# A change to a kernel

A Trainium2 kernel in Tile for eight cores. Each change is traced through the code before it is run; then its result is given, and at the end why.

## The inputs

From the reference program:

~~~python
kernel_name = 'mk_metaformer_d1_conv_nhwc768_r4_23c597'
~~~

The reference program's inputs, by name, type and shape, before any split over the cores:

~~~text
x: bfloat16 [2, 48, 48, 192]
L0_conv_registers: bfloat16 [16, 192]
L0_conv_qkv_w: bfloat16 [576, 192]
L0_conv_qkv_b: bfloat16 [576]
L0_conv_out_w: bfloat16 [192, 192]
L0_conv_out_b: bfloat16 [192]
L0_ffn_gate_w: bfloat16 [16, 192]
L0_ffn_w1: bfloat16 [16, 512, 192]
L0_ffn_w2: bfloat16 [16, 192, 512]
L0_ffn_w3: bfloat16 [16, 512, 192]
L0_ffn_sw1: bfloat16 [1024, 192]
L0_ffn_sw2: bfloat16 [192, 1024]
L0_ffn_sw3: bfloat16 [1024, 192]
~~~

## The kernel

This version passes the check below.

~~~python
import numpy as np
import ml_dtypes
import concourse.bass as bass
import concourse.tile as tile
from concourse import mybir
from concourse.kernels.custom_comms.mesh import tile_mesh_allgather_device
BF = mybir.dt.bfloat16
F16 = mybir.dt.float16
F32 = mybir.dt.float32
I32 = mybir.dt.int32
U32 = mybir.dt.uint32
U16 = mybir.dt.uint16
ACT = mybir.ActivationFunctionType
ALU = mybir.AluOpType
AX = mybir.AxisListType
PSUM = bass.MemoryType.PSUM
DRAM = bass.MemoryType.DRAM
CS = [0, 7, 14, 21, 28, 35, 41]
QR = [(0, 10), (4, 17), (11, 24), (18, 31), (25, 38), (32, 44), (38, 48)]
QOFF = [0, 120, 276, 432, 588, 744, 888]
NEG = -1.0e30
GC = [0, 10, 20, 30, 38, 48]
TS = [120, 120, 120, 96, 120]
TB = [0, 120, 240, 360, 456, 576]
CAP = 128
def input_shard_spec():
    return {}
def _consts():
    b = np.zeros((32, 1008), np.float32)
    for t in range(7):
        q0, q1 = QR[t]
        nq = q1 - q0
        blk = np.zeros((32, 12, nq), np.float32)
        for r in range(12):
            blk[r, r, :] = 1.0
        for i in range(7):
            kc = CS[t] + i
            for q in range(q0, q1):
                s = min(max(q - 3, 0), 41)
                ok = s <= kc <= s + 6 and not (t == 5 and kc == 41)
                blk[12 + i, :, q - q0] = 0.0 if ok else NEG
        b[:, QOFF[t]:QOFF[t] + 12 * nq] = blk.reshape(32, -1)
    mb = np.tile(b, (4, 1))
    mk = np.zeros((8, 32, 18, 7), np.float32)
    for p in range(8):
        for r in range(12):
            fq = 12 * p + r
            img, pos = divmod(fq, 48)
            s = min(max(pos - 3, 0), 41)
            for f in range(18):
                fk = 12 * p - 3 + f
                ok = 0 <= fk < 96 and fk // 48 == img and s <= fk % 48 <= s + 6
                mk[p, r, f, :] = 0.0 if ok else NEG
        for i in range(7):
            mk[p, 12 + i, :, i] = 1.0
        mk[p, 19] = 1.0
    mk = np.tile(mk.reshape(8, 32, 126), (1, 4, 1)).reshape(8 * 128, 126)
    ident = np.eye(128, dtype=np.float32)
    ir = np.zeros((128, 2, 192), np.float32)
    ir[:, 0, 0:128] = np.eye(128)
    for p in range(64, 128):
        ir[p, 1, 64 + p] = 1.0
    tri = np.triu(np.ones((128, 128), np.float32), 1)
    ones = np.ones((128, 128), np.float32)
    row = np.arange(128)
    cm = np.zeros((128, 4, 32), np.float32)
    cmk = np.zeros((128, 4, 16), np.float32)
    for j in range(4):
        cm[(row // 16) % 4 == j, j, :] = 1.0
        cmk[row // 32 == j, j, :] = 1.0
    cst = np.concatenate([ident, ir.reshape(128, 384), tri, ones, cm.reshape(128, 128), cmk.reshape(128, 64)], 1)
    bf = lambda a: np.ascontiguousarray(a).astype(ml_dtypes.bfloat16)
    return bf(mb), bf(mk), bf(cst)
def kernel(tc, ins, outs):
    nc = tc.nc
    v, s, g, pe, sp = nc.vector, nc.scalar, nc.gpsimd, nc.tensor, nc.sync
    x = ins["x"].rearrange("b h w d -> (b h w) d")
    qkv_w, qkv_b = ins["L0_conv_qkv_w"], ins["L0_conv_qkv_b"]
    regs, out_w, out_b = ins["L0_conv_registers"], ins["L0_conv_out_w"], ins["L0_conv_out_b"]
    gate_w = ins["L0_ffn_gate_w"]
    w1 = ins["L0_ffn_w1"].rearrange("e i d -> (e i) d")
    w3 = ins["L0_ffn_w3"].rearrange("e i d -> (e i) d")
    w2 = ins["L0_ffn_w2"].rearrange("e d i -> (e d) i")
    sw1, sw3, sw2 = ins["L0_ffn_sw1"], ins["L0_ffn_sw3"], ins["L0_ffn_sw2"]
    out = outs[0].rearrange("b h w d -> (b h w) d")
    mb_np, mk_np, cst_np = _consts()
    mb_d, mk_d, cst_d = (nc.inline_tensor(mb_np, name="c_mb"), nc.inline_tensor(mk_np, name="c_mk"),
                         nc.inline_tensor(cst_np, name="c_cst"))
    from contextlib import ExitStack
    with ExitStack() as es:
        W = es.enter_context(tc.sbuf_pool(name="wts", bufs=1))
        D = es.enter_context(tc.tile_pool(name="dr", bufs=1, space=DRAM))
        R = es.enter_context(tc.sbuf_pool(name="rot", bufs=2))
        P = es.enter_context(tc.tile_pool(name="ps", bufs=1, space=PSUM))
        ea = es.enter_context(ExitStack())
        A = ea.enter_context(tc.sbuf_pool(name="att", bufs=1, reuse_waits="tile"))
        pid = nc.partition_id()
        top = (12 * pid - 3 * ((pid + 7) >> 3)) * 48
        bot = (12 * pid + 12 - 3 * ((pid + 1) >> 3)) * 48
        top = top.with_bounds(min_val=0, max_val=4608 - 144)
        bot = bot.with_bounds(min_val=0, max_val=4608 - 144)
        own = pid * 576
        NB = {"s": 4, "m": 1, "o": 3}
        def ps(name, tag, dt=F32, n=512):
            return P.tile([128, n], dt, name=name, tag=tag, bufs=NB[tag])
        PEO = mybir.EngineType.PE
        es.enter_context(tc.manual_schedule(engines={mybir.EngineType.SP}))
        man = es.enter_context(ExitStack())
        pass
        s.preload_act_table_set("natural_log_exp_and_others")
        xh = A.tile([108, 8, 192], BF, name="xh")
        s.dma_start(out=xh[18:90], in_=x[bass.ds(own, 576), :].rearrange("(p t) d -> p t d", t=8))
        def tr(dst, src):
            o = dst if len(dst.shape) == 3 else dst.rearrange("p (a f) -> p a f", a=1)
            sp.dma_start_transpose(out=o, in_=src)
        wq = A.tile([128, 2, 576], BF, name="wq")
        sp.dma_start(out=xh[0:18], in_=x[bass.ds(top, 144), :].rearrange("(p t) d -> p t d", t=8))
        sp.dma_start(out=xh[90:108], in_=x[bass.ds(bot, 144), :].rearrange("(p t) d -> p t d", t=8))
        tr(wq[:, 0, :], qkv_w[:, 0:128])
        tr(wq[:, 1, :], qkv_w[:, 64:192])
        cst = W.tile([128, 960], BF, name="cst")
        ident = cst[:, 0:128]
        ires = cst[:, 128:512].rearrange("p (a d) -> p a d", a=2)
        tri = cst[:, 512:640]
        ones = cst[:, 640:768]
        cm = cst[:, 768:896].rearrange("p (j e) -> p j e", j=4)
        cmk = cst[:, 896:960].rearrange("p (j e) -> p j e", j=4)
        g.dma_start(out=wq[96:97, 0, :], in_=qkv_b.rearrange("(a n) -> a n", a=1))
        g.dma_start(out=cst[:], in_=cst_d[:, :])
        mk = A.tile([128, 126], BF, name="mk")
        g.dma_start(out=mk[:], in_=mk_d[bass.ds(pid * 128, 128), :])
        mb = A.tile([128, 1008], BF, name="mb")
        g.dma_start(out=mb[:], in_=mb_d[:, :])
        rg = A.tile([128, 2, 16], BF, name="rg")
        tr(rg[:, 0, :], regs[:, 0:128])
        tr(rg[:, 1, :], regs[:, 64:192])
        gw = W.tile([128, 2, 16], BF, name="gw")
        xr = A.tile([128, 2, 576], BF, name="xr")
        wo = A.tile([96, 2, 192], BF, name="wo")
        s.dma_start(out=wo[:], in_=out_w.rearrange("(a p) d -> p a d", a=2))
        tr(xr[:, 0, :], x[bass.ds(own, 576), 0:128])
        tr(xr[:, 1, :], x[bass.ds(own, 576), 64:192])
        tr(gw[:, 0, :], gate_w[:, 0:128])
        tr(gw[:, 1, :], gate_w[:, 64:192])
        sw1t = W.tile([128, 2, 1024], BF, name="sw1t")
        sw3t = W.tile([128, 2, 1024], BF, name="sw3t")
        sw2t = W.tile([128, 8, 192], BF, name="sw2t")
        for a, c0 in ((0, 0), (1, 64)):
            tr(sw1t[:, a, :], sw1[:, c0:c0 + 128])
            tr(sw3t[:, a, :], sw3[:, c0:c0 + 128])
        tr(sw2t[:], sw2[:, :])
        w1t, w3t, w2t = [], [], []
        def ld_w(c):
            t1 = W.tile([128, 2, 2048], BF, name=f"w1t{c}")
            t3 = W.tile([128, 2, 2048], BF, name=f"w3t{c}")
            t2 = W.tile([128, 4, 768], BF, name=f"w2t{c}")
            for a, c0 in ((0, 0), (1, 64)):
                tr(t1[:, a, :], w1[c * 2048:(c + 1) * 2048, c0:c0 + 128])
                tr(t3[:, a, :], w3[c * 2048:(c + 1) * 2048, c0:c0 + 128])
            tr(t2[:], w2[c * 768:(c + 1) * 768, :])
            w1t.append(t1)
            w3t.append(t3)
            w2t.append(t2)
        ld_w(0)
        ld_w(1)
        ld_w(2)
        eps1 = W.tile([128, 2], F32, name="eps1")
        v.memset(eps1[:, 0:1], 1e-6)
        v.memset(eps1[:, 1:2], 1e-5)
        mhalf = W.tile([128, 1], F32, name="mhalf")
        v.memset(mhalf[:], -0.5)
        xn = A.tile([108, 8, 320], BF, name="xn")
        xnv = xn[:].rearrange("p t (a w) -> p t a w", a=2)
        v.memset(xn[:, :, 96:160], 0.0)
        v.memset(xn[:, :, 96:97], 1.0)
        wqk = A.tile([128, 2, 24, 32], BF, name="wqk")
        g.memset(wqk[:], 0.0)
        vv = A.tile([126, 7, 12, 32], BF, name="vv")
        g.memset(vv[:, :, :, 16:32], 1.0)
        kreg = A.tile([128, 4, 128], BF, name="kreg")
        g.memset(kreg[:], 0.0)
        vreg = A.tile([128, 3, 128], BF, name="vreg")
        g.memset(vreg[:], 0.0)
        rgp = A.tile([128, 2, 8, 16], BF, name="rgp")
        g.memset(rgp[:], 0.0)
        mt = [A.tile([128, 384], BF, name=f"mt{i}") for i in range(2)]
        for m_ in mt:
            g.memset(m_[:], 1.0)
        wop = A.tile([96, 2, 12, 32], BF, name="wop")
        g.memset(wop[:], 0.0)
        xn2 = W.tile([128, 5, 320], BF, name="xn2")
        xn2v = xn2[:].rearrange("p t (a w) -> p t a w", a=2)
        g.memset(xn2[:, :, 96:160], 0.0)
        io16 = W.tile([128, 16], F32, name="io16")
        g.iota(io16[:], pattern=[[1, 16]], base=0, channel_multiplier=0, allow_small_or_imprecise_dtypes=True)
        slid = W.tile([128, 16], F32, name="slid")
        g.iota(slid[:], pattern=[[128, 16]], base=0, channel_multiplier=1, allow_small_or_imprecise_dtypes=True)
        iob = W.tile([1, 16], BF, name="iob")
        g.iota(iob[:], pattern=[[128, 16]], base=0, channel_multiplier=0, allow_small_or_imprecise_dtypes=True)
        lim = W.tile([128, 16], F32, name="lim")
        g.iota(lim[:], pattern=[[128, 16]], base=128, channel_multiplier=0, allow_small_or_imprecise_dtypes=True)
        iot = W.tile([128, 576], F16, name="iot")
        g.iota(iot[:], pattern=[[1, 576]], base=0, channel_multiplier=0, allow_small_or_imprecise_dtypes=True)
        meta = xn2[:, :, 256:264].bitcast(F32)
        for i in range(5):
            g.iota(meta[:, i, 0:1], pattern=[[0, 1]], base=TB[i], channel_multiplier=1, allow_small_or_imprecise_dtypes=True)
        zt = A.tile([128, 2112], BF, name="zt")
        g.memset(zt[:], 0.0)
        xs = D.tile([2048, 264], U16, name="xs")
        st = A.tile([108, 8, 6], F32, name="st")
        mv = A.tile([108, 8, 2], F32, name="mv")
        rs = A.tile([108, 8], F32, name="rs")
        for t in range(8):
            v.bn_stats(out=st[:, t, :], in_=xh[:, t, :])
        for t in range(8):
            v.bn_aggr(out=mv[:, t, :], in_=st[:, t, :])
        s.activation(out=rs[:], in_=mv[:, :, 1], func=ACT.Ln, bias=eps1[0:108, 0:1])
        s.activation(out=rs[:], in_=rs[:], func=ACT.Exp, scale=-0.5)
        nb = A.tile([108, 8], F32, name="nb")
        v.scalar_tensor_tensor(out=nb[:], in0=mv[:, :, 0], scalar=-1.0, in1=rs[:], op0=ALU.mult, op1=ALU.mult)
        for t in range(8):
            o, i = xnv[:, t, :, 0:96], xh[:, t, :].rearrange("p (a d) -> p a d", a=2)
            if t in (5, 6, 7):
                s.activation(out=o, in_=i, func=ACT.Identity, scale=rs[:, t:t + 1], bias=nb[:, t:t + 1])
            else:
                v.tensor_scalar(out=o, in0=i, scalar1=mv[:, t, 0:1], scalar2=rs[:, t:t + 1], op0=ALU.subtract, op1=ALU.mult)
        wz = A.tile([128, 512], BF, name="wz")
        v.memset(wz[:], 0.0)
        def warm(n):
            for _ in range(n):
                pw = ps("pw", "m")
                pe.matmul(pw[:], lhsT=wz[:, 0:128], rhs=wz[:], start=True, stop=True)
        warm(27)
        v.tensor_copy(wqk[32:64, 1, :, 0:16], wq[32:64, 1, 0:384].rearrange("p (h e) -> p h e", e=16))
        v.tensor_copy(wqk[64:128, 1, :, 0:16], wq[64:128, 1, 0:384].rearrange("p (h e) -> p h e", e=16))
        v.tensor_copy(wqk[0:97, 0, :, 0:16], wq[0:97, 0, 0:384].rearrange("p (h e) -> p h e", e=16))
        xf = A.tile([128, 2, 864], BF, name="xf")
        xk = A.tile([128, 2, 7, 126], BF, name="xk")
        pts = [ps(f"xt{a}", "s", BF, 1024) for a in range(2)]
        for t in range(8):
            for a in range(2):
                pe.transpose(pts[a][:, t * 108:(t + 1) * 108], xn[:, t, a * 128:(a + 1) * 128] if a == 0 else xn[:, t, 128:256],
                             ident[0:108, 0:108])
        warm(6)
        for a in range(2):
            o = xf[:, a, :].rearrange("p (q t) -> p q t", t=8)
            i = pts[a][:, 0:864].rearrange("p (t q) -> p q t", t=8)
            (v.tensor_copy if a == 0 else s.copy)(o, i)
        for a in range(2):
            f = xf[:, a, :].rearrange("p (f c) -> p f c", c=48)
            eng = (v, s)[a]
            cp = v.tensor_copy
            v.tensor_copy(xk[:, a, 0:6, :].rearrange("p t (f c) -> p t f c", c=7), f[:, :, 0:42].rearrange("p f (t c) -> p t f c", c=7))
            cp(xk[:, a, 6, :].rearrange("p (f c) -> p f c", c=7), f[:, :, 41:48])
        qT = A.tile([128, 3, 576], BF, name="qT")
        kT = A.tile([128, 3, 7, 126], BF, name="kT")
        ne = 0
        def ev(o, i):
            nonlocal ne
            ne += 1
            (v.tensor_copy if ne % 2 else s.copy)(o, i)
        def wl(a, h0):
            return wqk[:, a, h0:h0 + 4, :].rearrange("p h e -> p (h e)")
        def do_q(gg, h):
            pq = ps("pq", "o")
            for a in range(2):
                pe.matmul(pq[:, 0:288], lhsT=wl(a, gg * 4), rhs=xf[:, a, 144 + h * 288:144 + h * 288 + 288],
                          start=(a == 0), stop=(a == 1))
            ev(qT[:, gg, h * 288:(h + 1) * 288], pq[:, 0:288])
        def do_k(gg, t0, t1):
            pk = ps("pk", "o")
            n = (t1 - t0) * 126
            for a in range(2):
                pe.matmul(pk[:, 0:n], lhsT=wl(a, 12 + gg * 4), rhs=xk[:, a, t0:t1, :].rearrange("p t n -> p (t n)"),
                          start=(a == 0), stop=(a == 1))
            ev(kT[:, gg, t0:t1, :].rearrange("p t n -> p (t n)"), pk[:, 0:n])
        def do_v(t):
            pv = ps("pv", "o")
            for a in range(2):
                pe.matmul(pv[0:126, 0:192], lhsT=xk[:, a, t, :], rhs=wq[:, a, 384:576], start=(a == 0), stop=(a == 1))
            v.tensor_copy(vv[:, t, :, 0:16], pv[0:126, 0:192].rearrange("p (h e) -> p h e", e=16))
        preg = A.tile([128, 2, 576], BF, name="preg")
        g.memset(preg[64:128, 1, :], 0.0)
        def do_kreg():
            v.memset(rg[96:97, 0, :], 1.0)
            pr = ps("pr", "m")
            for gg in range(3):
                for a in range(2):
                    pe.matmul(pr[:, gg * 16:gg * 16 + 16], lhsT=wl(a, 12 + gg * 4), rhs=rg[:, a, :],
                              start=(a == 0), stop=(a == 1))
            kv = kreg[:].rearrange("p a b -> p (a b)")
            for gg in range(3):
                v.tensor_tensor(out=kv[:, gg * 192:gg * 192 + 64].rearrange("p (j r) -> p j r", j=4),
                                in0=pr[:, gg * 16:gg * 16 + 16].unsqueeze(1).broadcast_to([128, 4, 16]), in1=cmk, op=ALU.mult)
        def do_vreg():
            for lo, hi, a in ((0, 97, 0), (32, 64, 1), (64, 128, 1)):
                g.tensor_copy(rgp[lo:hi, a, :, :], rg[lo:hi, a, :].unsqueeze(1).broadcast_to([hi - lo, 8, 16]))
            pr2 = ps("pr2", "m")
            for a in range(2):
                pe.matmul(pr2[:, 0:192], lhsT=rgp[:, a, :, :].rearrange("p j r -> p (j r)"), rhs=wq[:, a, 384:576],
                          start=(a == 0), stop=(a == 1))
            for gg in range(3):
                q = slice(64, 128) if gg == 1 else slice(0, 64)
                o = vreg[q, gg, :].rearrange("p (j e) -> p j e", j=4)
                v.tensor_tensor(out=o[:, :, 0:16], in0=pr2[q, gg * 64:gg * 64 + 64].rearrange("p (j e) -> p j e", j=4),
                                in1=cm[q, :, 0:16], op=ALU.mult)
                g.tensor_copy(o[:, :, 16:32], cm[q, :, 16:32])
        def do_sreg(pr_, h):
            p2 = ps("p2", "o")
            m = 128 if pr_ == 0 else 64
            ks = (0, 1) if pr_ == 0 else (3,)
            for sl_ in ks:
                gg = 2 if sl_ == 3 else sl_
                pe.matmul(p2[0:m, 0:288], lhsT=kreg[:, sl_, 0:m], rhs=qT[:, gg, h * 288:(h + 1) * 288],
                          start=(sl_ == ks[0]), stop=(sl_ == ks[-1]))
            s.activation(out=preg[0:m, pr_, h * 288:(h + 1) * 288], in_=p2[0:m, 0:288], func=ACT.Exp, scale=0.25)
        woT = W.tile([128, 3, 192], BF, name="woT")
        def do_wo():
            g.tensor_copy(wop[:, :, :, 0:16], wo[:].rearrange("p a (h e) -> p a h e", e=16))
            po = ps("po", "m", BF, 1024)
            for gg in range(3):
                for a in range(2):
                    pe.transpose(po[:, gg * 192 + a * 96:gg * 192 + a * 96 + 96],
                                 wop[:, a, gg * 4:gg * 4 + 4, :].rearrange("p h e -> p (h e)"), ident[0:96, 0:96])
            v.tensor_copy(woT[:].rearrange("p g d -> p (g d)"), po[:, 0:576])
            g.dma_start(out=woT[16:17, 0, :], in_=out_b.rearrange("(a n) -> a n", a=1))
        oT = [W.tile([128, 384], BF, name=f"oT{a}") for a in range(5)]
        rr = W.tile([128, 5, 12], F32, name="rr")
        obank, closed = {}, {}
        def after(b, a):
            tc.add_manual_dep(b.ins, a.ins.name,
                              mybir.DependencyInfo(mybir.DependencyClass.NoSync, mybir.DependencyReason.DATA),
                              reason="order")
        qv = qT[:].rearrange("p g (r c) -> p g r c", c=48)
        prv = preg[:].rearrange("p g (r c) -> p g r c", c=48)
        shuf = [16 + i % 16 for i in range(32)]
        def open_q(a):
            ob = ps("ob", "o")
            obank[a] = ob
            w, n = GC[a + 1] - GC[a], TS[a]
            for gg in range(3):
                pe.matmul(ob[:, gg * n:(gg + 1) * n].rearrange("p (r c) -> p r c", c=w), lhsT=vreg[:, gg, :],
                          rhs=prv[:, gg // 2, :, GC[a]:GC[a + 1]], start=(gg == 0), stop=False, skip_group_check=True)
            if 3 * n % 32:
                pe.matmul(ob[:, 3 * n:3 * n + 24], lhsT=vreg[:, 0, :], rhs=preg[:, 0, 0:24], start=False, stop=False,
                          skip_group_check=True)
        def close_q(a):
            ob = obank[a]
            nb = (3 * TS[a] + 31) // 32
            n = nb * 32
            b3 = lambda t_: t_.rearrange("p (b r) -> p b r", r=32)
            d = R.tile([128, 384], F32, name="d", tag="d")
            v.transpose(out=d[:, 0:n], in_=ob[:, 0:n])
            v.reciprocal(rr[:, a, 0:nb], b3(d[:, 0:n])[:, :, 16])
            m_ = mt[a % 2]
            v.tensor_tensor(out=b3(m_[:, 0:n])[:, :, 0:16], in0=b3(d[:, 0:n])[:, :, 0:16],
                            in1=rr[:, a, 0:nb].unsqueeze(2).broadcast_to([128, nb, 16]), op=ALU.mult)
            closed[a] = v.transpose(out=oT[a][:, 0:n], in_=m_[:, 0:n])
        pbuf, lastexp = {}, {}
        def scores(t, pair):
            q0, q1 = QR[t]
            nq = q1 - q0
            n = 12 * nq
            js = (0, 1) if pair == 0 else (2, 3)
            sb = {j: ps("sc", "s") for j in js}
            for j in js:
                sl = slice(32 * j, 32 * j + 32)
                pe.matmul(sb[j][0:126, 0:3 * n].rearrange("p (g n) -> p g n", g=3), lhsT=mk[sl, :],
                          rhs=mb[sl, QOFF[t]:QOFF[t] + n].unsqueeze(1).broadcast_to([32, 3, n]), start=True, stop=False,
                          skip_group_check=True, tile_position=(32 * j, 0))
            for gg in range(3):
                for j in js:
                    sl = slice(32 * j, 32 * j + 32)
                    pe.matmul(sb[j][0:126, gg * n:(gg + 1) * n].rearrange("p (r c) -> p r c", c=nq),
                              lhsT=kT[sl, gg, t, :], rhs=qv[sl, gg, :, q0:q1], start=False, stop=(gg == 2),
                              skip_group_check=True, tile_position=(32 * j, 0))
            for j in js:
                p = R.tile([126, 468], BF, name="p", tag="p", bufs=10)
                lastexp[0] = s.activation(out=p[:, 0:3 * n], in_=sb[j][0:126, 0:3 * n], func=ACT.Exp, scale=0.25)
                pbuf[t, j] = p
        last = {0: 1, 1: 3, 2: 4, 3: 5, 4: 6}
        def av(t):
            q0, q1 = QR[t]
            nq = q1 - q0
            n = 12 * nq
            ov = [(a, max(q0, GC[a]), min(q1, GC[a + 1])) for a in range(5)]
            ov = [(a, c0, c1) for a, c0, c1 in ov if c0 < c1]
            for a, c0, c1 in ov:
                if a not in obank:
                    open_q(a)
            for a, c0, c1 in ov:
                w, m = GC[a + 1] - GC[a], TS[a]
                for gg in range(3):
                    for j in range(4):
                        pe.matmul(obank[a][32 * j:32 * j + 32, gg * m:(gg + 1) * m]
                                  .rearrange("p (r c) -> p r c", c=w)[:, :, c0 - GC[a]:c1 - GC[a]],
                                  lhsT=vv[:, t, gg * 4 + j, :],
                                  rhs=pbuf[t, j][:, gg * n:(gg + 1) * n].rearrange("p (r c) -> p r c", c=nq)[:, :, c0 - q0:c1 - q0],
                                  start=False, stop=False, skip_group_check=True, tile_position=(0, 32 * j))
            for a in range(5):
                if last[a] == t:
                    close_q(a)
        xrq = W.tile([128, 2, 576], BF, name="xrq")
        def do_xrq():
            for a in range(2):
                for q in range(5):
                    g.tensor_copy(xrq[:, a, TB[q]:TB[q + 1]].rearrange("p (r c) -> p r c", r=12),
                                  xr[:, a, :].rearrange("p (r c) -> p r c", c=48)[:, :, GC[q]:GC[q + 1]])
        xrf = xrq
        ts = [W.tile([128, 192], F32, name=f"ts{i}") for i in range(5)]
        xT2 = W.tile([128, 2, 576], BF, name="xT2")
        sel = [W.tile([128, 16], BF, name=f"sel{i}") for i in range(5)]
        scs = []
        pows, later = {}, []
        slots = xn2[:, :, 262:266].bitcast(F32)
        def post(i, late):
            k = TS[i]
            bank = ps("post", "m" if i < 3 else "o")
            rt = lambda nm, shp, dt=F32: W.tile(shp, dt, name=f"{nm}{i}")
            pp = bank
            for gg in range(3):
                pe.matmul(pp[0:k, 0:192], lhsT=oT[i][:, gg * k:(gg + 1) * k], rhs=woT[:, gg, :], start=(gg == 0), stop=False)
            for a in range(2):
                pe.matmul(pp[0:k, 0:192], lhsT=xrf[:, a, TB[i]:TB[i + 1]], rhs=ires[:, a, :], start=False, stop=(a == 1))
            st2, mv2, rs2 = rt("st2", [128, 6]), rt("mv2", [128, 2]), rt("rs2", [128, 1])
            v.bn_stats(out=st2[0:k], in_=pp[0:k, 0:192])
            v.bn_aggr(out=mv2[0:k], in_=st2[0:k])
            v.tensor_scalar(out=rs2[0:k], in0=mv2[0:k, 1:2], scalar1=1e-5, scalar2=None, op0=ALU.add)
            pows[i] = g.tensor_tensor(out=rs2[0:k], in0=rs2[0:k], in1=mhalf[0:k], op=ALU.pow)
            (s.copy if late else v.tensor_copy)(ts[i][0:k], pp[0:k, 0:192])
            v.tensor_scalar(out=xn2v[0:k, i, :, 0:96], in0=ts[i][0:k].rearrange("p (a d) -> p a d", a=2),
                            scalar1=mv2[0:k, 0:1], scalar2=rs2[0:k], op0=ALU.subtract, op1=ALU.mult)
            yield
            px = bank[:].bitcast(BF)[:, 384:640]
            for a in range(2):
                pe.transpose(px[:, a * 128:a * 128 + k], xn2[0:k, i, a * 128:a * 128 + 128], ident[0:k, 0:k])
            (s.copy if late else v.tensor_copy)(xT2[:, :, TB[i]:TB[i + 1]], px.rearrange("p (a n) -> p a n", a=2)[:, :, 0:k])
            yield
            pg = bank[:, 320:336]
            for a in range(2):
                pe.matmul(pg[0:k, 0:16], lhsT=xT2[:, a, TB[i]:TB[i + 1]], rhs=gw[:, a, :], start=(a == 0), stop=(a == 1))
            m8, i8 = rt("m8", [128, 8]), rt("i8", [128, 8], U32)
            s12 = rt("s12", [128, 2, 16], BF)
            nm, ex = rt("nm", [128, 1]), rt("ex", [128, 17])
            lg = pg[0:k, 0:16]
            v.max(out=m8[0:k], in_=lg)
            v.max_index(out=i8[0:k], in_max=m8[0:k], in_values=lg)
            v.tensor_tensor(out=s12[0:k], in0=io16[0:k].unsqueeze(1).broadcast_to([k, 2, 16]),
                            in1=i8[0:k, 0:2].unsqueeze(2).broadcast_to([k, 2, 16]), op=ALU.is_equal)
            v.tensor_tensor(out=sel[i][0:k], in0=s12[0:k, 0, :], in1=s12[0:k, 1, :], op=ALU.add)
            v.tensor_scalar(out=nm[0:k], in0=m8[0:k, 0:1], scalar1=(-0.5 if late else -1.0), scalar2=None, op0=ALU.mult)
            sm, r2 = meta[0:k, i, 1:2], meta[0:k, i, 2:3]
            if late:
                after(s.activation(out=ex[0:k, 0:16], in_=lg, func=ACT.Tanh, scale=0.5, bias=nm[0:k]), lastexp[0])
                after(s.activation(out=ex[0:k, 16:17], in_=m8[0:k, 1:2], func=ACT.Tanh, scale=0.5, bias=nm[0:k]), lastexp[0])
            else:
                s.activation(out=ex[0:k, 0:16], in_=lg, func=ACT.Exp, bias=nm[0:k], accum_out=sm)
                lastexp[1] = s.activation(out=ex[0:k, 16:17], in_=m8[0:k, 1:2], func=ACT.Exp, bias=nm[0:k])
            yield
            prk = bank[:, 336:352]
            pe.matmul(prk[0:k, 0:16], lhsT=ones[0:1, 0:k], rhs=iob[:], start=True, stop=False)
            for i2 in range(i):
                pe.matmul(prk[0:k, 0:16], lhsT=ones[0:TS[i2], 0:k], rhs=sel[i2][0:TS[i2]], start=False, stop=False)
            pe.matmul(prk[0:k, 0:16], lhsT=tri[0:k, 0:k], rhs=sel[i][0:k], start=False, stop=True)
            ov, rk, sli, jk = rt("ov", [128, 16]), rt("rk", [128, 16]), rt("sli", [128, 2], I32), rt("jk", [128, 16])
            v.tensor_tensor(out=ov[0:k], in0=prk[0:k, 0:16], in1=lim[0:k], op=ALU.is_ge)
            v.scalar_tensor_tensor(out=rk[0:k], in0=ov[0:k], scalar=65536.0, in1=prk[0:k, 0:16], op0=ALU.mult, op1=ALU.add)
            for h in range(2):
                v.scalar_tensor_tensor(out=jk[0:k], in0=s12[0:k, h, :], scalar=1.0, in1=rk[0:k], op0=ALU.mult, op1=ALU.mult,
                                       accum_out=slots[0:k, i, h:h + 1])
            v.tensor_copy(sli[0:k], slots[0:k, i, :])
            if late:
                v.tensor_scalar(out=ex[0:k], in0=ex[0:k], scalar1=-1.0, scalar2=1.0, op0=ALU.mult, op1=ALU.add)
                v.reciprocal(ex[0:k, 0:16], ex[0:k, 0:16])
                v.reciprocal(r2, ex[0:k, 16:17])
                v.tensor_reduce(out=sm, in_=ex[0:k, 0:16], axis=AX.X, op=ALU.add)
            else:
                v.tensor_scalar(out=sm, in0=sm, scalar1=0.5, scalar2=8.0, op0=ALU.mult, op1=ALU.add)
                v.tensor_scalar(out=r2, in0=ex[0:k, 16:17], scalar1=0.5, scalar2=0.5, op0=ALU.mult, op1=ALU.add)
            for h in range(2):
                sc = g.indirect_dma_start(out=xs[:], out_offset=bass.IndirectOffsetOnAxis(ap=sli[0:k, h:h + 1], axis=0),
                                          in_=xn2[0:k, i, 0:264].bitcast(U16), in_offset=None, bounds_check=2047, oob_is_err=False)
                later.append((i, sc))
                for o in scs:
                    tc.declare_no_dep(sc.ins, o.ins, reason="distinct rows")
                scs.append(sc)
            yield
        active = []
        def slot():
            for p in list(active):
                try:
                    next(p)
                except StopIteration:
                    active.remove(p)
        for gg in range(3):
            for h in range(2):
                do_q(gg, h)
        for gg in range(3):
            do_k(gg, 0, 4)
        scores(0, 0)
        scores(0, 1)
        do_kreg()
        do_v(0)
        do_v(1)
        do_vreg()
        scores(1, 0)
        for gg in range(3):
            do_k(gg, 4, 7)
        for t in range(2, 7):
            do_v(t)
        for pr_ in range(2):
            for h in range(2):
                do_sreg(pr_, h)
        do_wo()
        do_xrq()
        g.dma_start(out=xs[0:1024, :].rearrange("(p t) c -> p (t c)", t=8), in_=zt[:].bitcast(U16))
        g.dma_start(out=xs[1024:2048, :].rearrange("(p t) c -> p (t c)", t=8), in_=zt[:].bitcast(U16))
        for t in range(1, 7):
            if t > 1:
                scores(t, 0)
            scores(t, 1)
            av(t - 1)
            if t == 3:
                for _ in post(0, False):
                    pass
            if t == 5:
                for _ in post(1, False):
                    pass
        av(6)
        ea.close()
        B = es.enter_context(tc.sbuf_pool(name="moe", bufs=1, reuse_waits="tile"))
        gens = [post(i, True) for i in (2, 3, 4)]
        for stp in range(5):
            for p in gens:
                next(p, None)
        for i, sc in later:
            if i >= 1:
                after(sc, pows[3 if i == 1 else 4])
        hs = B.tile([128, 8, 576], BF, name="hs")
        acc = None
        def silu_mult(bank, n, o):
            sg = R.tile([128, 240], BF, name="sg", tag="sg", bufs=3)
            after(s.activation(out=sg[:, 0:n], in_=bank[:, 0:n], func=ACT.Silu), lastexp[0])
            i0, i1 = bank[:, n:2 * n], sg[:, 0:n]
            if len(o.shape) == 3:
                i0, i1 = (t_.rearrange("p (b c) -> p b c", b=2) for t_ in (i0, i1))
            v.tensor_tensor(out=o, in0=i0, in1=i1, op=ALU.mult)
        def shared(ibs, c):
            n = c.stop - c.start
            bank = ps("sh", "s")
            first = True
            for wi, w_ in enumerate((sw1t, sw3t)):
                for bi, ib in enumerate(ibs):
                    o0 = (wi * len(ibs) + bi) * n
                    for a in range(2):
                        pe.matmul(bank[:, o0:o0 + n], lhsT=w_[:, a, ib * 128:ib * 128 + 128], rhs=xT2[:, a, c],
                                  start=first, stop=(a == 1), skip_group_check=True)
                        first = False
            if len(ibs) == 1:
                silu_mult(bank, n, hs[:, ibs[0], c])
            else:
                silu_mult(bank, 2 * n, hs[:, ibs[0]:ibs[0] + 2, c])
        acc = [None] * 3
        def aslot(i, k):
            return acc[i // 2][0:k, (i % 2) * 192:(i % 2) * 192 + 192]
        def zdown(i):
            k = TS[i]
            if i % 2 == 0:
                acc[i // 2] = ps("acc", "o")
            for ib in range(8):
                pe.matmul(aslot(i, k), lhsT=hs[:, ib, TB[i]:TB[i + 1]], rhs=sw2t[:, ib, :],
                          start=(ib == 0 and i % 2 == 0), stop=False, skip_group_check=True)
        for ib in range(8):
            shared((ib,), slice(0, 240))
        zdown(0)
        zdown(1)
        for ib in range(8):
            shared((ib,), slice(240, 456))
        zdown(2)
        zdown(3)
        for ib in range(0, 8, 2):
            shared((ib, ib + 1), slice(456, 576))
        zdown(4)
        tb = B.tile([128, 16, 4], F32, name="tb")
        rd = []
        xe = []
        for c in range(4):
            xc = B.tile([128, 2, 512], BF, name=f"xe{c}")
            xe.append(xc)
            for a in range(2):
                rd.append(sp.dma_start_transpose(out=xc[:, a, :].bitcast(U16).rearrange("p (a f) -> p a f", a=1),
                                                 in_=xs[c * 512:c * 512 + 512, a * 128:a * 128 + 128]))
            if c == 0:
                rd.append(s.dma_start(out=tb[:].bitcast(U16), in_=xs[:, 256:264].rearrange("(e p) c -> p e c", p=128)))
        ld_w(3)
        for r_ in rd:
            for sc in scs:
                tc.add_manual_dep(r_.ins, sc.ins.name,
                                  mybir.DependencyInfo(mybir.DependencyClass.Sync, mybir.DependencyReason.DATA),
                                  reason="scatter rows")
        wsl = W.tile([128, 16], F32, name="wsl")
        t1_ = W.tile([128, 16], F32, name="t1_")
        t2_ = W.tile([128, 16], F32, name="t2_")
        v.tensor_scalar(out=t1_[:], in0=tb[:, :, 1], scalar1=2.0, scalar2=-16.0, op0=ALU.mult, op1=ALU.add)
        v.reciprocal(t1_[:], t1_[:])
        v.tensor_scalar(out=t2_[:], in0=tb[:, :, 2], scalar1=2.0, scalar2=-2.0, op0=ALU.mult, op1=ALU.add)
        v.tensor_tensor(out=wsl[:], in0=tb[:, :, 3], in1=slid[:], op=ALU.not_equal)
        v.tensor_tensor(out=wsl[:], in0=wsl[:], in1=t2_[:], op=ALU.mult)
        v.scalar_tensor_tensor(out=wsl[:], in0=wsl[:], scalar=1.0, in1=t1_[:], op0=ALU.add, op1=ALU.mult)
        es.enter_context(tc.manual_schedule(engines={PEO}))
        ys, hts = [], []
        def comb(ex):
            C = R.tile([128, 576], BF, name="C", tag="C", bufs=3)
            v.tensor_scalar(out=C[:], in0=iot[:], scalar1=tb[:, ex, 0:1], scalar2=wsl[:, ex:ex + 1],
                            op0=ALU.is_equal, op1=ALU.mult)
            for i in range(5):
                k = TS[i]
                pe.matmul(aslot(i, k), lhsT=C[:, TB[i]:TB[i + 1]], rhs=ys[ex][:], start=False, stop=(ex == 15),
                          skip_group_check=True)
        def down(ex):
            c, el = divmod(ex, 4)
            py = ps("py", "m")
            for ib in range(4):
                pe.matmul(py[:, 0:192], lhsT=hts[ex][:, ib * 128:ib * 128 + 128], rhs=w2t[c][:, ib, el * 192:el * 192 + 192],
                          start=(ib == 0), stop=(ib == 3))
            y = R.tile([128, 192], BF, name="y", tag="y", bufs=3)
            s.copy(y[:], py[:, 0:192])
            ys.append(y)
        for ex in range(16):
            c, el = divmod(ex, 4)
            p1 = ps("pe1", "s")
            p3 = ps("pe3", "s")
            for (pt_, wt) in ((p1, w1t[c]), (p3, w3t[c])):
                for ib in range(4):
                    o0 = el * 512 + ib * 128
                    for a in range(2):
                        pe.matmul(pt_[:, ib * 128:ib * 128 + 128], lhsT=wt[:, a, o0:o0 + 128],
                                  rhs=xe[c][:, a, el * 128:el * 128 + 128], start=(a == 0), stop=(a == 1))
            sg = R.tile([128, 512], BF, name="sge", tag="sge")
            s.activation(out=sg[:], in_=p1[:], func=ACT.Silu)
            ht = R.tile([128, 512], BF, name="ht", tag="ht")
            v.tensor_tensor(out=ht[:], in0=p3[:], in1=sg[:], op=ALU.mult)
            hts.append(ht)
            if ex >= 1:
                down(ex - 1)
            if ex >= 2:
                comb(ex - 2)
        down(15)
        comb(14)
        comb(15)
        every = B.tile([96, 48, 192], BF, name="every")
        grp = [list(range(8))]
        res = []
        for i in range(5):
            k = TS[i]
            r_ = W.tile([k, 192], BF, name=f"res{i}")
            v.tensor_tensor(out=r_[:], in0=aslot(i, k), in1=ts[i][0:k], op=ALU.add)
            res.append(r_)
        ov_ = out.rearrange("(n w) d -> n w d", w=48)
        with tc.collective(replica_groups=grp, shared_outs=[every[:]], sems=6) as cc:
            for i in range(5):
                cs = slice(GC[i], GC[i + 1])
                inc = cc.remote_dma_broadcast_einops(
                    every[:, cs, :], res[i][:].rearrange_multi_partition("(r w) d -> r w d", r=12),
                    remote_sem=cc.sems[i], local_sem=cc.sems[5], repeat="R r w d -> S (R r) w d")
                cc.wait_inc(cc.sems[i], inc, acquire=[every[:, cs, :]])
            cc.wait_inc(cc.sems[5], 5 * nc.gpsimd.remote_dma_broadcast_local_sem_inc,
                        acquire_for_writing=[r_[:] for r_ in res], block_collective=True)
        for i in range(5):
            (sp, s)[i % 2].dma_start(out=ov_[:, GC[i]:GC[i + 1], :], in_=every[:, GC[i]:GC[i + 1], :])
~~~

## The check

Each version is built for the chip and then run in the instruction-level simulator with its race detector on. The run must end, and the outputs must be finite and agree with the reference within bounds. A version can fail by a data race, a semaphore race, a deadlock, NaN or inf, wrong values, a read of memory that it has not written, or a refusal by the build. The simulator fills memory that was never written with NaN and refuses most reads of bytes that still belong to an earlier tile. Tile gives a tile its slot at its first write; tiles of one tag take their slots in the order in which the code first writes them, while other ready work may be reordered; a deadlock over slots is found when the kernel is built.

## Change 1, to the kernel above

~~~diff
--- before.py
+++ after.py
@@ -106,7 +106,7 @@
         PEO = mybir.EngineType.PE
         es.enter_context(tc.manual_schedule(engines={mybir.EngineType.SP}))
         man = es.enter_context(ExitStack())
-        pass
+        man.enter_context(tc.manual_schedule(engines={PEO}))
         s.preload_act_table_set("natural_log_exp_and_others")
         xh = A.tile([108, 8, 192], BF, name="xh")
         s.dma_start(out=xh[18:90], in_=x[bass.ds(own, 576), :].rearrange("(p t) d -> p t d", t=8))
@@ -227,9 +227,9 @@
         wz = A.tile([128, 512], BF, name="wz")
         v.memset(wz[:], 0.0)
         def warm(n):
+            pw = ps("pw", "m")
             for _ in range(n):
-                pw = ps("pw", "m")
-                pe.matmul(pw[:], lhsT=wz[:, 0:128], rhs=wz[:], start=True, stop=True)
+                pe.matmul(pw[:], lhsT=wz[:, 0:128], rhs=wz[:], start=True, stop=True, skip_group_check=True)
         warm(27)
         v.tensor_copy(wqk[32:64, 1, :, 0:16], wq[32:64, 1, 0:384].rearrange("p (h e) -> p h e", e=16))
         v.tensor_copy(wqk[64:128, 1, :, 0:16], wq[64:128, 1, 0:384].rearrange("p (h e) -> p h e", e=16))
@@ -258,7 +258,7 @@
         def ev(o, i):
             nonlocal ne
             ne += 1
-            (v.tensor_copy if ne % 2 else s.copy)(o, i)
+            (v.tensor_copy if ne % 2 or ne > 10 else s.copy)(o, i)
         def wl(a, h0):
             return wqk[:, a, h0:h0 + 4, :].rearrange("p h e -> p (h e)")
         def do_q(gg, h):
@@ -498,44 +498,42 @@
         for gg in range(3):
             do_k(gg, 0, 4)
         scores(0, 0)
+        do_kreg()
         scores(0, 1)
-        do_kreg()
         do_v(0)
         do_v(1)
-        do_vreg()
-        scores(1, 0)
         for gg in range(3):
             do_k(gg, 4, 7)
-        for t in range(2, 7):
-            do_v(t)
-        for pr_ in range(2):
-            for h in range(2):
-                do_sreg(pr_, h)
+        scores(1, 0)
+        do_vreg()
+        for h in range(2):
+            do_sreg(0, h)
+        do_v(2)
+        scores(1, 1)
+        for h in range(2):
+            do_sreg(1, h)
         do_wo()
         do_xrq()
         g.dma_start(out=xs[0:1024, :].rearrange("(p t) c -> p (t c)", t=8), in_=zt[:].bitcast(U16))
         g.dma_start(out=xs[1024:2048, :].rearrange("(p t) c -> p (t c)", t=8), in_=zt[:].bitcast(U16))
+        po_ = [post(i, i > 0) for i in range(5)]
+        nx = lambda i: next(po_[i], None)
+        slotA = {5: (0,), 6: (0, 1)}
+        slotB = {3: (0,), 4: (0,), 5: (1, 0), 6: (2, 1)}
         for t in range(1, 7):
             if t > 1:
                 scores(t, 0)
-            scores(t, 1)
+                for i in slotA.get(t, ()):
+                    nx(i)
+                if t < 6:
+                    do_v(t + 1)
+                scores(t, 1)
             av(t - 1)
-            if t == 3:
-                for _ in post(0, False):
-                    pass
-            if t == 5:
-                for _ in post(1, False):
-                    pass
+            for i in slotB.get(t, ()):
+                nx(i)
         av(6)
         ea.close()
         B = es.enter_context(tc.sbuf_pool(name="moe", bufs=1, reuse_waits="tile"))
-        gens = [post(i, True) for i in (2, 3, 4)]
-        for stp in range(5):
-            for p in gens:
-                next(p, None)
-        for i, sc in later:
-            if i >= 1:
-                after(sc, pows[3 if i == 1 else 4])
         hs = B.tile([128, 8, 576], BF, name="hs")
         acc = None
         def silu_mult(bank, n, o):
@@ -570,17 +568,28 @@
             for ib in range(8):
                 pe.matmul(aslot(i, k), lhsT=hs[:, ib, TB[i]:TB[i + 1]], rhs=sw2t[:, ib, :],
                           start=(ib == 0 and i % 2 == 0), stop=False, skip_group_check=True)
-        for ib in range(8):
-            shared((ib,), slice(0, 240))
+        c0, c1_ = slice(0, 240), slice(240, 456)
+        seq = [0, 1, "1", "2", 2, 3, "3", "1", "2", 4, 5, "4", "3", "2", 6, "3", "4", 7, "4", "3", "4", "1"]
+        for u in seq:
+            if isinstance(u, str):
+                nx(int(u))
+            else:
+                shared((u,), c0)
+        for p_ in po_:
+            for _ in p_:
+                pass
         zdown(0)
         zdown(1)
         for ib in range(8):
-            shared((ib,), slice(240, 456))
+            shared((ib,), c1_)
         zdown(2)
         zdown(3)
         for ib in range(0, 8, 2):
             shared((ib, ib + 1), slice(456, 576))
         zdown(4)
+        for i, sc in later:
+            if i >= 1:
+                after(sc, pows[{1: 2, 2: 3}.get(i, 4)])
         tb = B.tile([128, 16, 4], F32, name="tb")
         rd = []
         xe = []
@@ -607,7 +616,6 @@
         v.tensor_tensor(out=wsl[:], in0=tb[:, :, 3], in1=slid[:], op=ALU.not_equal)
         v.tensor_tensor(out=wsl[:], in0=wsl[:], in1=t2_[:], op=ALU.mult)
         v.scalar_tensor_tensor(out=wsl[:], in0=wsl[:], scalar=1.0, in1=t1_[:], op0=ALU.add, op1=ALU.mult)
-        es.enter_context(tc.manual_schedule(engines={PEO}))
         ys, hts = [], []
         def comb(ex):
             C = R.tile([128, 576], BF, name="C", tag="C", bufs=3)
~~~

### Trace

1. Hunks in order.
   - Hunk 1: PE enters a manual schedule from the start instead of just before the expert loop.
   - Hunk 2: `warm` takes one `pw` tile (tag "m") per call instead of one per matmul, with `skip_group_check`.
   - Hunk 3: `ev` sends calls after the tenth to VectorE.
   - Hunk 4: reorders the prologue (`do_kreg`, `do_k`, `do_vreg`, `do_sreg`, `do_v`). It also turns the `post` calls into five generators stepped through `slotA` and `slotB`, with `late` true for i > 0, and drops the old `gens` loop and its `after`.
   - Hunk 5: interleaves the remaining `post` stages with `shared` through `seq`, then drains them. It maps `later` to `pows[{1: 2, 2: 3}.get(i, 4)]`.
   - Hunk 6: removes the later PE manual schedule. PSUM tags stay `NB = {"s": 4, "m": 1, "o": 3}`.

2. Hunk 1. `man.enter_context(tc.manual_schedule(engines={PEO}))` hangs on `man`, which `es` holds to the end, so every PE instruction falls under it and the removed later line loses nothing. PE instructions now stand in code order. The Trainium skill's TensorE page also says MATMULs start and complete in program order. Any PE instruction that waits for a slot therefore holds up all PE work written after it.

3. Hunk 2. `pw` is one [128, 512] fp32 tile in the single "m" bank. Trips 1, 2 and 27 all use `start=True, stop=True` on the same bytes, and nobody reads them. `warm(6)` takes a second tile after the first is released. Its only accessors are PE matmuls that come earlier in order. It closes.

4. Hunk 3. `do_q` calls `ev` six times and `do_k` six times, so calls 11 and 12 now go to VectorE. Call 11 went there already, so only call 12 moves. VectorE may read PSUM and write SBUF, so the operand is legal.

5. Hunk 4, prologue: is any data used before it is made?
   - `scores(1, 0)` and `scores(1, 1)` need `kT[..., 1, :]`, written by `do_k(gg, 0, 4)` earlier.
   - `av(0)` needs `vv` for t=0, and `do_v(0)` precedes it. `do_v(1)` and `do_v(2)` are also in the prologue.
   - In the loop, `do_v(t + 1)` at t=2 makes 3 and at t=5 makes 6, ahead of `av(3)` at t=4 and `av(6)` after the loop.
   - `open_q` reads both halves of `preg`. `do_sreg(0, h)` and `do_sreg(1, h)` both precede t=1.
   - The order is sound.

6. Tag "o", three banks, now under PE order. Do `ob` and `pv` tiles fit?
   - `av(0)` opens ob0. `do_v(3)` uses another bank, and `av(1)` opens ob1 and closes ob0.
   - At t=3, `do_v(4)` comes with ob1 live, then `av(2)` opens ob2.
   - At t=4, `do_v(5)` takes the third bank beside ob1 and ob2 and is released by its copy. Then `av(3)` opens ob3 (queries 18 to 31 touch quarters 1, 2 and 3), so three are live, and it closes ob1.
   - At t=5, `do_v(6)` sits beside ob2 and ob3. `av(4)` closes ob2.
   - At t=6, `av(5)` opens ob4 and closes ob3.
   - At most three are live at once, and no release depends on later PE work. It closes for "o".

7. Tag "p", ten buffers. Eight tiles (t=0 and t=1) exist before `av(0)`. At t=2 four more are written, after `av(0)` has been issued and can free t=0's four. Eight are live at most, so it fits.

8. Tag "m", one bank. `pr`, `pr2` and `po` are each evacuated before the next. The `post` tiles follow: `bank = ps("post", "m" if i < 3 else "o")`, so posts 0, 1 and 2 all draw on the single bank. Each generator has four `yield`s. Stage 1 is the projection and norm, stage 2 the `px` transposes, stage 3 the `pg` gate, and stage 4 the `prk` matmuls, which write `bank[:, 336:352]` of the same tile. A post's bank is thus in use by PE until its fourth `next`.

9. Run `nx` by hand with `slotA = {5: (0,), 6: (0, 1)}` and `slotB = {3: (0,), 4: (0,), 5: (1, 0), 6: (2, 1)}`.
   - t=3 B: post 0 stage 1, which takes the "m" bank.
   - t=4 B: post 0 stage 2.
   - t=5 A: post 0 stage 3.
   - t=5 B, tuple (1, 0): post 1 stage 1 first, then post 0 stage 4.

   So the PE order holds `pe.matmul(pp[0:k, 0:192], lhsT=oT[i]...)` of post 1 ahead of `pe.matmul(prk[0:k, 0:16], lhsT=ones[0:1, 0:k], rhs=iob[:], ...)` of post 0.

10. Can post 1's first matmul get a slot? It is the first write of its tile, so the slot is asked for there. The only "m" bank belongs to post 0's tile, whose release depends on all its accessors, the `prk` matmuls and the VectorE reads `ov` and `rk` among them. Those matmuls stand behind post 1's matmul in the manual PE order. Post 1's matmul waits for the release, the release waits for `prk`, and `prk` waits its turn on PE. That is a cycle with no escape, as PE may not move `prk` forward.

11. Is the order really fixed, or might `prk` run early? Without the manual schedule, `prk` of post 0 depends only on `sel[0]` and constants and could be hoisted. Hunk 1 removes that freedom. In the earlier code posts 0 and 1 were each run to exhaustion, and only posts 2, 3 and 4 were interleaved, on one "m" bank and two "o" banks. That rotation never overlapped two "m" posts.

12. The same shape recurs at t=6. Slot A gives post 0 its end and post 1 stage 2. Slot B's (2, 1) then starts post 2 on "m" before post 1's stage 3, and post 1's stage 4 comes only at the first `"1"` in `seq`. This is a second cycle of the same kind.

13. Hunk 5, the rest. Posts 3 and 4 use "o" after `av(6)`, and both drain before `zdown(0)` asks for `acc`. In the `after` edges, scatter 1 waits on `pows[2]`, scatter 2 on `pows[3]`, and scatters 3 and 4 on `pows[4]`. None of those pows depends on its scatter. `lastexp[0]` at post 1's stage 3 is already that of `scores(6, 1)`, since slot B runs after it. No separate fault appears here.

14. Weighing. The new operands are legal, and no uninitialised read or capacity excess was found. The deciding fact is the single "m" bank shared by overlapping posts 0 and 1 with PE pinned to code order. It is met on every schedule, and slot cycles are found while the kernel is built. The forecast is a deadlock, met first at post 1's stage 1 at t=5.

Verdict before the run: it deadlocks (chance of passing: 4 in 100).

### Result

The version deadlocked.

~~~text
concourse.bass_interp.DeadlockException: Deadlock detected!
Tile post_830 (needed by I-831, InstMatmult from kernel.py::422) is waiting for a slot of tag 'm' of pool 'ps' (bufs=1); all of that tag's slots are held by post_660.
If the tiles on a line above must be live at the same time, raise bufs= for their tag or give some of them another tag.
Core 0, ins I-832, InstMatmult from kernel.py::422 deadlocked waiting for instruction I-831, InstMatmult from kernel.py::422 to start in instruction I-832
Core 0, ins I-833, InstMatmult from kernel.py::422 deadlocked waiting for instruction I-832, InstMatmult from kernel.py::422 to start in instruction I-833
Core 0, ins I-834, InstMatmult from kernel.py::424 deadlocked waiting for instruction I-833, InstMatmult from kernel.py::422 to start in instruction I-834
Core 0, ins I-835, InstMatmult from kernel.py::424 deadlocked waiting for instruction I-834, InstMatmult from kernel.py::424 to start in instruction I-835
Core 0, ins I-839, InstBNStats from kernel.py::426 deadlocked waiting for instruction I-835, InstMatmult from kernel.py::424 to complete in instruction I-839
Core 0, ins I-840, InstBNStatsAggregate from kernel.py::427 deadlocked waiting for instruction I-839, InstBNStats from kernel.py::426 to complete in instruction I-840
Core 0, ins I-841, InstTensorScalarPtr from kernel.py::428 deadlocked waiting for instruction I-840, InstBNStatsAggregate from kernel.py::427 to complete in instruction I-841
Core 0, ins I-842, InstTensorTensor from kernel.py::429 deadlocked waiting for instruction I-841, InstTensorScalarPtr from kernel.py::428 to complete in instruction I-842
Core 0, ins I-843, InstTensorCopy from kernel.py::430 deadlocked waiting for instruction I-839, InstBNStats from kernel.py::426 to complete in instruction I-843
Core 0, ins I-844, InstTensorScalarPtr from kernel.py::431 deadlocked waiting for instruction I-84
~~~

## Trying a fix

Steps 9 and 10 found it: `post_830` is post 1's bank, `post_660` post 0's, and I-831 is post 1's first projection matmul. Step 12 names the same slip for post 2. Each "m" post must issue stage 4 before the next starts; reordering `slotB` needs no ninth bank.

~~~diff
--- before.py
+++ after.py
@@ -520,5 +520,5 @@
         nx = lambda i: next(po_[i], None)
         slotA = {5: (0,), 6: (0, 1)}
-        slotB = {3: (0,), 4: (0,), 5: (1, 0), 6: (2, 1)}
+        slotB = {3: (0,), 4: (0,), 5: (0, 1), 6: (1,)}
         for t in range(1, 7):
             if t > 1:
~~~

Post 0 now issues stage 4 before post 1 starts. Post 1 runs stage 3 at t=6 and stage 4 at the first "1" of `seq`, just before post 2 starts at "2". Post 2's fourth stage falls to the drain, but `sel[2]` still precedes its readers. Scatter 1 waits for `pows[2]`, which needs no scatter. Bank counts do not grow. A fault of the early PE order, hidden by the deadlock, remains the main risk. Chance of passing: 83 in 100.

The patched version passed the check.

The run confirms that both overlaps on tag "m" are gone and that the early PE order closes in the simulator; the patched version was not run on a chip. The patch cures the fault. It gives up starting post 2 at t=6, between post 1's stages 2 and 3, and leaves post 2's stage 4 to the drain. The drain follows `seq` at once and posts 3 and 4 have issued all their stages by then, so turning the last `"1"` into `"2"` would leave the order of the instructions the same.

## Why change 1 failed

The deciding rule is the code's PE order plus the stated one that a tile gets its slot at its first write: on a one-slot tag under a pinned engine, the holder's last use on that engine must stand before the next tile's first write.

Before the change, posts 0 and 1 each ran to exhaustion, and posts 2, 3 and 4 had one "m" slot and two "o" slots between them.

On a chip. The build stops while the instructions are being ordered, so no program exists and nothing reaches a chip.

The trace in hindsight. Step 10 decided it, and steps 8 and 9 supply the correct order.

Step 11 is false in "depends only on `sel[0]` and constants": `prk` shares a bank with `pg`, which `v.max`, `v.max_index` and the `Exp` activation read, and Tile serializes same-bank pairs of two engines within a tensor. The finding does not rest on it.

Step 12's second cycle is real by the printed order but not shown by the message. The patched version lacks it, as post 2 there starts only at the first `"2"` in `seq`, after post 1's stage 4. Steps 6 and 7 hold: at most three "o" tiles in the loop and eight live `p` tiles.

To carry over. When a change pins an engine to code order and interleaves generators that share a one-slot tag, list each tile's first write and last use in that order, and check that the holder's last use on that engine comes before the next tile's first write, and that no use of the holder on another engine waits for pinned work that stands after that write.
